# A change to a kernel

A Trainium2 kernel in raw Bass. Each change is traced through the code before it is run; then its result is given, and at the end why.

## The inputs

From the reference program:

~~~python
kernel_name = 'mk_gnn_preln_d4_gnn_r8_c6f7a5'
~~~

The reference program's inputs, by name, type and shape:

~~~text
x: float32 [6250, 96]
src: int32 [200000]
dst: int32 [200000]
edge_attr_32: float32 [200000, 32]
L0_gnn_W_in: float32 [96, 96]
L0_gnn_b_in: float32 [96]
L0_gnn_gcn_W: float32 [3, 96, 96]
L0_gnn_gcn_b: float32 [3, 96]
L0_gnn_W_out: float32 [96, 96]
L0_gnn_b_out: float32 [96]
L1_gnn_W1: float32 [96, 96]
L1_gnn_b1: float32 [96]
L1_gnn_a1: float32 [1]
L1_gnn_W2: float32 [96, 96]
L1_gnn_b2: float32 [96]
L2_gnn_mW1: float32 [128, 96]
L2_gnn_mb1: float32 [96]
L2_gnn_mW2: float32 [96, 96]
L2_gnn_mb2: float32 [96]
L2_gnn_gW1: float32 [128, 96]
L2_gnn_gb1: float32 [96]
L2_gnn_gW2: float32 [96, 1]
L2_gnn_gb2: float32 [1]
L2_gnn_uW1: float32 [192, 96]
L2_gnn_ub1: float32 [96]
L2_gnn_uW2: float32 [96, 96]
L2_gnn_ub2: float32 [96]
L2_gnn_ln_g: float32 [96]
L2_gnn_ln_b: float32 [96]
L3_gnn_qW: float32 [96, 96]
L3_gnn_kW: float32 [96, 96]
L3_gnn_vW: float32 [96, 96]
~~~

## The kernel

This version passes the check below. Parts that the changes do not touch are left out, as marked.

~~~python
from contextlib import ExitStack
import numpy as np
import concourse.bass as bass
from concourse import mybir
F32 = mybir.dt.float32
BF16 = mybir.dt.bfloat16
I32 = mybir.dt.int32
ALU = mybir.AluOpType
ACT = mybir.ActivationFunctionType
AX_X = mybir.AxisListType.X
N = 6250
E = 200000
D = 96
ED = 32
HEADS = 4
DH = D // HEADS
P = 128
TILES = -(-N // P)
NPAD = TILES * P
FULL = N // P
REST = N - FULL * P
GRP = 4
GROUPS = -(-TILES // GRP)
CH = 125
STEPS = E // CH
U = 16
ITER = STEPS // (2 * U)
assert CH * STEPS == E and ITER * 2 * U == STEPS
EG = 4
MW = D + 1
AW = D + HEADS
ACCS = 3
TRASH = P
AROWS = 50 * P
assert AROWS >= N + TRASH
GW = 3 * D
BIASES = ["L0_gnn_b_in", "L0_gnn_b_out", "L1_gnn_b1", "L1_gnn_b2", "L2_gnn_mb1", "L2_gnn_gb1", "L2_gnn_mb2",
          "L2_gnn_ub1", "L2_gnn_ub2", "L2_gnn_ln_g", "L2_gnn_ln_b"]
WEIGHTS = ["W_in_T", "gcn_T0", "gcn_T1", "gcn_T2", "W_out_T", "L1_gnn_W1", "L1_gnn_W2", "mW1_x", "gW1_x",
           "L2_gnn_mW2", "uW1_x", "uW1_a", "L2_gnn_uW2", "L3_gnn_qW", "L3_gnn_kW", "L3_gnn_vW"]
C_ID, C_TRI, C_IOTA = 0, P, 2 * P
C_BEFORE = C_IOTA + GRP * P
C_TRASH = C_BEFORE + P
C_GRP = C_TRASH + 1
C_W = C_GRP + GROUPS
PASS_L2, PASS_L3 = 5, 6
def shape_constants():
    c = np.zeros((P, C_W), np.float32)
    c[:, C_ID:C_ID + P] = np.eye(P)
    c[:, C_TRI:C_TRI + P] = np.triu(np.ones((P, P)))
    c[:, C_IOTA:C_IOTA + GRP * P] = np.arange(GRP * P)
    c[:, C_BEFORE:C_BEFORE + P] = np.tril(np.ones((P, P)), -1)
    c[:, C_TRASH] = N + np.arange(P)
    c[:, C_GRP:C_GRP + GROUPS] = np.arange(GROUPS) * GRP * P
    return c
def build(nc, x, src, dst, src_rows, edge_t, consts, weights, bias, gcn_b, scalars, gate_w, mg_edge, out):
    def dram(name, shape, dt=F32):
        return nc.dram_tensor(name, shape, dt, kind="Internal").ap()
    table = dram("table", (NPAD, D))
    table_mg = dram("table_mg", (NPAD, 2 * D))
    table_q = dram("table_q", (NPAD, D))
    table_kv = dram("table_kv", (NPAD, 2 * D))
    run_d = dram("run_d", (E, D))
    run_m = dram("run_m", (E, MW))
    acc_d = [dram(f"acc{a}", (AROWS, AW)) for a in range(ACCS)]
    def by_chunk(ap):
        return ap.rearrange("(p s) f -> p s f", p=CH)
    def by_tile(ap):
        return ap.rearrange("(t p) f -> p t f", p=P)
    with ExitStack() as ctx:
        def sb(name, shape, dt=F32):
            return ctx.enter_context(nc.sbuf_tensor(name, shape, dt))
        def ps(name, shape, dt=F32):
            return ctx.enter_context(nc.psum_tensor(name, shape, dt))
        def sem(name):
            return ctx.enter_context(nc.semaphore(name))
        X = sb("X", [P, TILES, D])
        H = sb("H", [P, TILES, D])
        T = sb("T", [P, TILES, D])
        V = sb("V", [P, TILES, D])
        AGG = sb("AGG", [P, TILES, AW])
        G = sb("G", [P, 2, U, GW])
        A = sb("A", [P, 2, U, 2 * D])
        R = sb("R", [CH, 2, U, AW])
        M = sb("M", [CH, U, AW])
        EA = sb("EA", [P, 2, EG, CH])
        keep = sb("keep", [CH, STEPS])
        kp = sb("kp", [CH, 2, U])
        si = [sb(f"si{h}", [CH, U], I32) for h in (0, 1)]
        di = [sb(f"di{h}", [CH, U], I32) for h in (0, 1)]
        ai = [sb(f"ai{h}", [CH, U], I32) for h in (0, 1)]
        small = sb("small", [CH, 4, U * HEADS])
        C = sb("C", [P, C_W])
        W = sb("W", [D, len(WEIGHTS), D])
        B = sb("B", [P, len(BIASES) + 3, D])
        gw2 = sb("gw2", [P, D])
        sc = sb("sc", [P, 2])
        BD = sb("BD", [P, EG, 2, D])
        hT = sb("hT", [D, 2, GRP * P])
        deg = sb("deg", [P, TILES])
        dinv = sb("dinv", [P, TILES])
# ... lines 102 to 111 left out
        OH = M[:, :, :].rearrange("p u f -> p (u f)")[:, 0:2 * GRP * P].rearrange("p (k n) -> p k n", k=2)
        g_flat = G[:, :, :, :].rearrange("p h u f -> p (h u f)")
        a_flat = A[:, :, :, :].rearrange("p h u f -> p (h u f)")
        lo_bits = [a_flat[0:CH, h * U * P // 2:(h + 1) * U * P // 2].bitcast(BF16).rearrange("p (u f) -> p u f", u=U)
                   for h in (0, 1)]
        hi_bits = [g_flat[0:CH, h * 1024:h * 1024 + U * 64 // 2].bitcast(BF16).rearrange("p (u f) -> p u f", u=U)
                   for h in (0, 1)]
        same = [a_flat[0:CH, h * U * P:h * U * P + U * CH].rearrange("p (u j) -> p u j", u=U) for h in (0, 1)]
        srow = V[:, :, :].rearrange("p t f -> p (t f)")[0:CH, 0:2 * U * CH].bitcast(I32).rearrange(
            "p (h u j) -> p h u j", h=2, u=U)
        stmp = T[:, :, :].rearrange("p t f -> p (t f)")[0:CH, 0:U * CH].rearrange("p (u j) -> p u j", u=U)
        gmg = [G[0:CH, h, :, 0:2 * D] for h in (0, 1)]
        p_tr = [ps(f"p_tr{k}", [P, 512]) for k in (0, 1)]
        p_mm = [ps(f"p_mm{k}", [P, 512]) for k in (0, 1)]
        p_e = [ps(f"p_e{k}", [P, 512]) for k in range(4)]
        inputs_landed = sem("inputs_landed")
        zeros_landed = sem("zeros_landed")
        cleared = sem("cleared")
        bd_cleared = sem("bd_cleared")
        onehot_ready = sem("onehot_ready")
        onehot_used = sem("onehot_used")
        deg_counted = sem("deg_counted")
        deg_ready = sem("deg_ready")
# ... lines 135 to 139 left out
        hT_ready = sem("hT_ready")
        product = sem("product")
        product_used = sem("product_used")
        table_ready = sem("table_ready")
        table_stored = sem("table_stored")
        idx_landed = [sem(f"idx_landed{h}") for h in (0, 1)]
        rows_landed = [[sem(f"rows_landed{n}_{h}") for h in (0, 1)] for n in range(7)]
        rows_used = [sem(f"rows_used{h}") for h in (0, 1)]
        sums_ready = [sem(f"sums_ready{h}") for h in (0, 1)]
        sums_stored = [sem(f"sums_stored{h}") for h in (0, 1)]
        ends_landed = sem("ends_landed")
        open_ready = sem("open_ready")
        edge_landed = [sem(f"edge_landed{h}") for h in (0, 1)]
# ... lines 153 to 169 left out
        pool_passed = sem("pool_passed")
        sp_passed = sem("sp_passed")
        out_stored = sem("out_stored")
        block = ctx.enter_context(nc.Block())
        def wait(eng, s, v):
            if not isinstance(v, int) or v > 0:
                eng.wait_ge(s, v)
        def turns(eng, body, n):
            if n in (0, PASS_L2, PASS_L3):
                body(0)
                with eng.Fori(1, ITER) as i:
                    body(i)
            else:
                with eng.Fori(0, ITER) as i:
                    body(i)
        def passed(eng, s):
            eng.sem_inc(s, 1)
        n_inputs = 15
        @block.sync
        def _(sp):
            def load(to, of, slow=False):
                sp.dma_start(to, of, allow_slow_non_contiguous=slow).then_inc(inputs_landed, 16)
            load(C[:, :], consts)
            load(dst_i, dst.rearrange("(p s) -> p s", p=CH))
# ... lines 194 to 199 left out
            load(sc[:, :], scalars.unsqueeze(0).to_broadcast((P, 2)))
            sp.wait_ge(bd_cleared, 2)
            for a in range(EG):
                load(BD[a * ED:(a + 1) * ED, a, :, :], mg_edge)
            load(X[:, 0:FULL, :], by_tile(x[0:FULL * P, :]))
            load(X[0:REST, FULL, :], x[FULL * P:N, :])
            sp.wait_ge(cleared, 1)
            for a in range(ACCS):
                sp.dma_start(acc_d[a].rearrange("(p t) f -> p (t f)", p=P),
                             g_flat[:, 0:AROWS // P * AW]).then_inc(zeros_landed, 16)
            def put_table(k, to, of):
                sp.wait_ge(table_ready, k)
                sp.dma_start(by_tile(to), of).then_inc(table_stored, 16)
            def load_src(h, i):
                sp.dma_start(si[h][:, :], src.rearrange("(p s) -> p s", p=CH)[:, bass.ds(i * (2 * U) + U * h, U)]
                             ).then_inc(idx_landed[h], 16)
            def sum_pass(n, run):
                def body(i, last=False):
                    for h in (0, 1):
                        sp.wait_ge(rows_landed[n][h], (i + 1) * (16 * U))
                        passed(sp, sp_passed)
                        if not last:
                            load_src(h, i + 1)
                        if n == PASS_L2 and not last:
                            load_edges(h, i + 1)
                        sp.wait_ge(sums_ready[h], i + (n * ITER + 1))
                        passed(sp, sp_passed)
                        sp.dma_start(by_chunk(run)[:, bass.ds(i * (2 * U) + U * h, U), :],
                                     R[:, h, :, 0:run.shape[1]]).then_inc(sums_stored[h], 16)
                load_src(0, 0)
                load_src(1, 0)
                if n == PASS_L2:
                    load_edges(0, 0)
                    load_edges(1, 0)
                with sp.Fori(0, ITER - 1) as i:
                    body(i)
                body(ITER - 1, last=True)
            def load_edges(h, i):
                wait(sp, edge_added, i * 8 + (4 * h - 4) if not isinstance(i, int) or i > 0 else 0)
                passed(sp, sp_passed)
                sp.dma_start(EA[:, h, :, :], edge_t[:, bass.ds(i * (2 * U // EG) + (U // EG) * h, U // EG), :]
                             ).then_inc(edge_landed[h], 16)
            for n in range(5):
                put_table(n + 1, table, T[:, :, :])
                sum_pass(n, run_d)
            put_table(6, table_mg[:, 0:D], T[:, :, :])
            put_table(6, table_mg[:, D:2 * D], V[:, :, :])
            sum_pass(PASS_L2, run_m)
            put_table(7, table_q, T[:, :, :])
            put_table(7, table_kv[:, 0:D], V[:, :, :])
            put_table(7, table_kv[:, D:2 * D], AGG[:, :, 0:D])
            def load_l3(h, i):
                load_src(h, i)
                sp.dma_start(di[h][:, :], dst.rearrange("(p s) -> p s", p=CH)[:, bass.ds(i * (2 * U) + U * h, U)]
                             ).then_inc(idx_landed[h], 16)
                sp.dma_start(srow[:, h, :, :],
                             src_rows[bass.ds(i * (2 * U) + U * h, U), :].unsqueeze(0).to_broadcast((CH, U, CH))
                             ).then_inc(srow_landed[h], 16)
            sp.wait_ge(table_stored, 16 * 10)
            load_l3(0, 0)
            load_l3(1, 0)
            with sp.Fori(0, ITER - 1) as i:
                for h in (0, 1):
                    sp.wait_ge(rows_landed[PASS_L3][h], (i + 1) * (32 * U))
                    passed(sp, sp_passed)
                    sp.wait_ge(targets_ready, i * 2 + (1 + h))
                    passed(sp, sp_passed)
                    load_l3(h, i + 1)
            for a in range(ACCS):
                steps = len(range(a, U, ACCS))
                sp.wait_ge(scattered[a], 16 * steps * 2 * ITER)
            sp.wait_ge(comb_ready, 2 * ITER)
            by = [AGG[:, :, :].rearrange("p t f -> p (t f)"), g_flat, a_flat]
            for a in range(ACCS):
# ... lines 274 to 276 left out
            sp.dma_start(by_tile(out[0:FULL * P, :]), X[:, 0:FULL, :]).then_inc(out_stored, 16)
            sp.dma_start(out[FULL * P:N, :], X[0:REST, FULL, :]).then_inc(out_stored, 16)
            sp.wait_ge(out_stored, 32)
        @block.gpsimd
        def _(pool):
            pool.memset(g_flat[:, 0:AROWS // P * AW], 0.0).then_inc(cleared, 1)
            def gather(to, of, at, s):
                pool.indirect_dma_start(out=to, out_offset=None, in_=of,
                                        in_offset=bass.IndirectOffsetOnAxis(ap=at, axis=0)).then_inc(s, 16)
            def sum_pass(n, of, run, stored):
                width, w = of.shape[1], run.shape[1]
                def body(i):
                    for h in (0, 1):
                        wait(pool, rows_used[h], i + n * ITER)
                        pool.wait_ge(idx_landed[h], i * 16 + (n * ITER + 1) * 16)
                        passed(pool, pool_passed)
                        for j in range(U):
                            gather(G[0:CH, h, j, 0:width], of, si[h][:, j:j + 1], rows_landed[n][h])
                pool.wait_ge(table_stored, stored)
                turns(pool, body, n)
                for h in (0, 1):
                    pool.wait_ge(sums_stored[h], 16 * (n + 1) * ITER)
                for t in range(TILES):
                    gather(AGG[:, t, 0:w], run, ends[:, t:t + 1], ends_landed)
            pool.wait_ge(zeros_landed, 16 * ACCS)
            for n in range(5):
                sum_pass(n, table, run_d, 16 * (n + 1))
            sum_pass(PASS_L2, table_mg, run_m, 16 * 7)
            def gathers(h, i, n=PASS_L3):
                wait(pool, rows_used[h], i + PASS_L3 * ITER)
                pool.wait_ge(idx_landed[h], i * 32 + (PASS_L3 * ITER * 16 + 32))
                passed(pool, pool_passed)
                for j in range(U):
                    gather(G[0:CH, h, j, 0:D], table_q, si[h][:, j:j + 1], rows_landed[n][h])
                    gather(G[0:CH, h, j, D:3 * D], table_kv, di[h][:, j:j + 1], rows_landed[n][h])
            def scatters(h, i):
                pool.wait_ge(comb_ready, i * 2 + (1 + h))
                for j in range(U):
                    a = j % ACCS
                    steps = len(range(a, U, ACCS))
                    wait(pool, scattered[a], i * (32 * steps) + 16 * (h * steps + j // ACCS))
                    passed(pool, pool_passed)
                    pool.indirect_dma_start(out=acc_d[a],
                                            out_offset=bass.IndirectOffsetOnAxis(ap=ai[h][:, j:j + 1], axis=0),
                                            in_=R[:, h, j, :], in_offset=None,
                                            compute_op=ALU.add).then_inc(scattered[a], 16)
            pool.wait_ge(table_stored, 16 * 10)
            gathers(0, 0)
            gathers(1, 0)
            scatters(0, 0)
            with pool.Fori(1, ITER) as i:
                gathers(0, i)
                scatters(1, i + (-1))
                gathers(1, i)
                scatters(0, i)
            scatters(1, ITER - 1)
        @block.tensor
        def _(pe):
            pe.wait_ge(inputs_landed, 16 * n_inputs)
            ident = C[:, C_ID:C_ID + P]
            counts = p_e[0][:, 0:TILES]
            def count(i, h, first=False, last=False):
                pe.wait_ge(onehot_ready, i * 2 + (1 + h))
                for j in range(U):
                    mm = pe.matmul(counts, lo_bits[h][:, j, :], hi_bits[h][:, j, 0:TILES],
                                   start=first and j == 0, stop=last and j == U - 1)
                mm.then_inc(onehot_used, 1)
# ... lines 344 to 354 left out
            def dense(h_in, ws):
                at["stage"] += 1
                pe.wait_ge(nodes_ready, at["stage"])
                def turn(g):
                    k = at["turn"] + g
                    wait(pe, hT_ready, k - 1)
                    for t in range(GRP * g, min(GRP * g + GRP, TILES)):
                        o = (t - GRP * g) * P
                        mm = pe.transpose(p_tr[k % 2][0:D, o:o + P], h_in[:, t, 0:D], ident)
                    mm.then_inc(turned, 1)
                turn(0)
                for g in range(GROUPS):
                    if g + 1 < GROUPS:
                        turn(g + 1)
                    k = at["turn"] + g
                    pe.wait_ge(hT_ready, k + 1)
                    for w in ws:
                        wait(pe, product_used, at["mm"] - 1)
                        for t in range(GRP * g, min(GRP * g + GRP, TILES)):
                            o = t - GRP * g
                            mm = pe.matmul(p_mm[at["mm"] % 2][:, o * D:(o + 1) * D],
                                           hT[:, k % 2, o * P:(o + 1) * P], W[:, WEIGHTS.index(w), :],
                                           start=True, stop=True)
                        mm.then_inc(product, 1)
                        at["mm"] += 1
                at["turn"] += GROUPS
            def close(n, w):
                for g in range(GROUPS):
                    pe.wait_ge(open_ready, n * GROUPS + g + 1)
                    wait(pe, product_used, at["mm"] - 1)
                    for t in range(GRP * g, min(GRP * g + GRP, TILES)):
                        o = t - GRP * g
                        mm = pe.matmul(p_mm[at["mm"] % 2][:, o * w:(o + 1) * w], OH[:, g % 2, o * P:(o + 1) * P],
                                       R[:, 1, U - 1, 0:w], start=True, stop=True)
                    mm.then_inc(product, 1)
                    at["mm"] += 1
            dense(H, ["W_in_T"])
            for n in range(3):
                dense(H, [f"gcn_T{n}"])
                close(n, D)
            dense(H, ["W_out_T"])
            dense(H, ["L1_gnn_W1"])
            close(3, D)
            dense(H, ["L1_gnn_W2"])
            close(4, D)
            dense(H, ["mW1_x", "gW1_x"])
            def edge_products(i):
                for h in (0, 1):
                    pe.wait_ge(edge_landed[h], i * 16 + 16)
                    for g in range(U // EG):
                        k = i * (2 * U // EG) + (h * U // EG + g - 1)
                        wait(pe, edge_added, k)
                        for c in (0, 1):
                            mm = pe.matmul(p_e[2 * (g % 2) + c][0:CH, 0:4 * D], EA[:, h, g, :],
                                           BD[:, 2 * c:2 * c + 2, :, :].rearrange("p a b f -> p (a b f)"),
                                           start=True, stop=True)
                        mm.then_inc(edge_product, 1)
            turns(pe, edge_products, PASS_L2)
            close(PASS_L2, MW)
# ... lines 414 to 418 left out
            def combine(i):
                for h in (0, 1):
                    pe.wait_ge(msg_ready, i * 2 + (1 + h))
                    wait(pe, comb_ready, i * 2 + h)
                    for j in range(U):
                        mm = pe.matmul(p_e[j // 4][0:CH, (j % 4) * P:(j % 4) * P + AW], same[h][:, j, :], M[:, j, :],
                                       start=True, stop=True)
                    mm.then_inc(combined, 1)
            turns(pe, combine, PASS_L3)
        @block.scalar
        def _(act):
            act.wait_ge(inputs_landed, 16 * n_inputs)
            at = {"turn": 0, "mm": 0}
            def root(k):
                act.wait_ge(root_wanted, k)
                act.activation(st[:, 1, :], st[:, 0, :], ACT.Sqrt).then_inc(root_ready, 1)
            def dense(n_w):
                for g in range(GROUPS):
                    k = at["turn"]
                    act.wait_ge(turned, k + 1)
                    if g >= 2:
                        act.wait_ge(product, at["mm"] + (g - 1) * n_w)
                    cols = min(GRP, TILES - GRP * g) * P
                    act.activation(hT[:, k % 2, 0:cols], p_tr[k % 2][0:D, 0:cols], ACT.Copy).then_inc(hT_ready, 1)
                    at["turn"] += 1
                at["mm"] += n_w * GROUPS
            def close():
                at["mm"] += GROUPS
            root(1)
            root(2)
            dense(1)
            for n in range(3):
                dense(1)
                close()
            dense(1)
            root(3)
            dense(1)
            close()
            dense(1)
            close()
            root(4)
            dense(2)
            def gelus(i):
                for h in (0, 1):
                    act.wait_ge(edge_added, i * (2 * U // EG) + (h + 1) * (U // EG))
                    wait(act, sums_ready[h], i + PASS_L2 * ITER)
                    act.activation(A[0:CH, h, :, :], gmg[h], ACT.Gelu).then_inc(gelu_done, 1)
                    act.wait_ge(gelu_done, i * 2 + (1 + h))
                    act.sem_inc(rows_used[h], 1)
                    act.wait_ge(logit_ready, i * 2 + (1 + h))
                    act.activation(small[:, 1, 0:U], small[:, 0, 0:U], ACT.Sigmoid,
                                   bias=sc[0:CH, 1:2]).then_inc(gate_ready, 1)
# ... lines 471 to 497 left out
        def _(dve):
            at = {"mm": 0, "root": 0, "table": 0}
            nodes = [P, TILES, D]
            def per_node(ap):
                return ap.unsqueeze(2).to_broadcast(nodes)
            def per_feature(name):
                k = BIASES.index(name) if name in BIASES else len(BIASES) + int(name)
                return B[:, k, :].unsqueeze(1).to_broadcast(nodes)
# ... lines 506 to 515 left out
            dve.tensor_copy(dst_hi, dst_hi.bitcast(I32))
            dve.tensor_copy(dst_lo, dst_lo.bitcast(I32))
            dve.tensor_tensor(open_c[:, :], open_c[:, :], C[0:CH, C_ID + CH - 1:C_ID + CH], ALU.is_gt)
            dve.tensor_scalar(lastg[:, 1:GROUPS], C[0:CH, C_GRP + 1:C_GRP + GROUPS], lastg[:, 0:1], -1.0,
                              ALU.subtract, ALU.mult)
            dve.drain()
            dve.wait_ge(zeros_landed, 16 * ACCS)
            def onehots(i):
                for h in (0, 1):
                    wait(dve, onehot_used, i * 2 + (h - 1) if not isinstance(i, int) or i > 0 else 0)
                    at_step = bass.ds(i * (2 * U) + U * h, U)
                    dve.tensor_tensor(lo_bits[h][:, :, :], dst_lo[:, at_step].unsqueeze(2).to_broadcast([CH, U, P]),
                                      C[0:CH, C_IOTA:C_IOTA + P].unsqueeze(1).to_broadcast([CH, U, P]), ALU.is_equal)
                    dve.tensor_tensor(hi_bits[h][:, :, 0:TILES],
                                      dst_hi[:, at_step].unsqueeze(2).to_broadcast([CH, U, TILES]),
                                      C[0:CH, C_IOTA:C_IOTA + TILES].unsqueeze(1).to_broadcast([CH, U, TILES]),
                                      ALU.is_equal).then_inc(onehot_ready, 1)
            turns(dve, onehots, 0)
            dve.wait_ge(onehot_used, 2 * ITER)
            dve.tensor_copy(deg[:, :], p_e[0][:, 0:TILES]).then_inc(deg_ready, 1)
            def rsqrt(v_plus):
                at["root"] += 1
                dve.tensor_scalar(st[:, 0, :], st[:, 0, :], v_plus, None, ALU.add).then_inc(root_wanted, 1)
                dve.wait_ge(root_ready, at["root"])
                dve.reciprocal(st[:, 2, :], st[:, 1, :])
# ... lines 541 to 567 left out
            def norm(to, of, tmp, finish):
                dve.tensor_reduce(st[:, 3, :], of[:, :, :], AX_X, ALU.add)
                dve.drain()
                dve.tensor_scalar(st[:, 3, :], st[:, 3, :], 1.0 / D, None, ALU.mult)
                dve.drain()
                dve.tensor_tensor(to[:, :, :], of[:, :, :], per_node(st[:, 3, :]), ALU.subtract)
                dve.drain()
                dve.tensor_tensor(tmp[:, :, :], to[:, :, :], to[:, :, :], ALU.mult)
                dve.drain()
                dve.tensor_reduce(st[:, 0, :], tmp[:, :, :], AX_X, ALU.add)
                dve.drain()
                dve.tensor_scalar(st[:, 0, :], st[:, 0, :], 1.0 / D, None, ALU.mult)
                dve.drain()
                rsqrt(1e-5)
                dve.tensor_tensor(to[:, :, :], to[:, :, :], per_node(st[:, 2, :]), ALU.mult)
                dve.drain()
                finish()
            def relu_nodes(ap):
                dve.tensor_scalar(ap[:, :, :], ap[:, :, :], 0.0, None, ALU.max).then_inc(nodes_ready, 1)
                dve.drain()
            def dense(tos, ready=False):
                if ready:
                    dve.sem_inc(nodes_ready, 1)
                for g in range(GROUPS):
                    for to in tos:
                        dve.wait_ge(product, at["mm"] + 1)
                        n_t = min(GRP, TILES - GRP * g)
                        dve.tensor_copy(to[:, GRP * g:GRP * g + n_t, 0:D],
                                        p_mm[at["mm"] % 2][:, 0:n_t * D].rearrange("p (t f) -> p t f", t=n_t)
                                        ).then_inc(product_used, 1)
                        at["mm"] += 1
                dve.drain()
            def running_sums(n, h, i, msg, w):
                for j in range(U):
                    before = R[:, h, j - 1, 0:w] if j else R[:, 1 - h, U - 1, 0:w]
                    dve.drain()
                    if j == 0:
                        wait(dve, sums_stored[h], i * 16 + n * ITER * 16)
                    op = dve.scalar_tensor_tensor(out=R[:, h, j, 0:w], in0=before, scalar=kp[:, h, j:j + 1],
                                                  in1=msg[:, j, :], op0=ALU.mult, op1=ALU.add)
                op.then_inc(sums_ready[h], 1)
            def keep_of(h, i):
                dve.tensor_copy(kp[:, h, :], keep[:, bass.ds(i * (2 * U) + U * h, U)])
            def node_sums(n, w):
                shape = [P, TILES, w]
                def open_nodes(g):
                    k = n * GROUPS + g
                    if g >= 2:
                        dve.wait_ge(product, at["mm"] - 1)
                    dve.tensor_scalar(OH[:, g % 2, :], C[0:CH, C_IOTA:C_IOTA + GRP * P], lastg[:, g:g + 1],
                                      open_c[:, 0:1], ALU.is_equal, ALU.mult).then_inc(open_ready, 1)
                dve.drain()
                open_nodes(0)
                dve.wait_ge(ends_landed, 16 * TILES * (n + 1))
                dve.tensor_tensor(AGG[:, :, 0:w], AGG[:, :, 0:w], has_in[:, :].unsqueeze(2).to_broadcast(shape),
                                  ALU.mult)
                dve.drain()
                for g in range(GROUPS):
                    if g + 1 < GROUPS:
                        open_nodes(g + 1)
                    dve.wait_ge(product, at["mm"] + 1)
                    n_t = min(GRP, TILES - GRP * g)
                    to = AGG[:, GRP * g:GRP * g + n_t, 0:w]
                    dve.tensor_tensor(to, to, p_mm[at["mm"] % 2][:, 0:n_t * w].rearrange("p (t f) -> p t f", t=n_t),
                                      ALU.add).then_inc(product_used, 1)
                    at["mm"] += 1
                dve.drain()
            def gcn(n, bias_name):
                dense([T])
                at["table"] += 1
                dve.tensor_tensor(T[:, :, :], T[:, :, :], per_node(dinv[:, :]), ALU.mult).then_inc(table_ready, 1)
                def body(i):
                    for h in (0, 1):
                        dve.wait_ge(rows_landed[n][h], (i + 1) * (16 * U))
                        keep_of(h, i)
                        running_sums(n, h, i, G[0:CH, h, :, 0:D], D)
                        dve.drain()
                        dve.sem_inc(rows_used[h], 1)
                turns(dve, body, n)
                node_sums(n, D)
                agg = AGG[:, :, 0:D]
                dve.tensor_tensor(agg, agg, T[:, :, :], ALU.add)
                dve.drain()
                dve.tensor_tensor(agg, agg, per_node(dinv[:, :]), ALU.mult)
                dve.drain()
                dve.tensor_tensor(agg, agg, per_feature(bias_name), ALU.add)
                dve.drain()
            def add_to_x(of):
                dve.tensor_tensor(X[:, :, :], X[:, :, :], of, ALU.add)
                dve.drain()
            agg = AGG[:, :, 0:D]
            dve.memset(R[:, :, :, :], 0.0)
            norm(H, X, T, lambda: relu_nodes(H))
            dense([T])
            dve.tensor_tensor(T[:, :, :], T[:, :, :], per_feature("L0_gnn_b_in"), ALU.add)
            dve.drain()
            dve.tensor_scalar(H[:, :, :], T[:, :, :], 0.0, None, ALU.max).then_inc(nodes_ready, 1)
            for n in range(3):
                gcn(n, str(n))
# ... lines 667 to 675 left out
            dve.drain()
            dve.scalar_tensor_tensor(out=H[:, :, :], in0=agg, scalar=0.0, in1=T[:, :, :], op0=ALU.max,
                                     op1=ALU.add).then_inc(nodes_ready, 1)
            gcn(4, "L1_gnn_b2")
            add_to_x(agg)
            norm(H, X, T, lambda: relu_nodes(H))
            dense([T, V])
            dve.tensor_tensor(T[:, :, :], T[:, :, :], per_feature("L2_gnn_mb1"), ALU.add)
            dve.tensor_tensor(V[:, :, :], V[:, :, :], per_feature("L2_gnn_gb1"), ALU.add).then_inc(table_ready, 6 - 5)
            dve.drain()
            def gated(i):
                n = PASS_L2
                for h in (0, 1):
                    keep_of(h, i)
                    dve.wait_ge(rows_landed[n][h], (i + 1) * (16 * U))
                    for g in range(U // EG):
                        dve.wait_ge(edge_product, i * (2 * U // EG) + (h * U // EG + g + 1))
                        for c in (0, 1):
                            rows = G[0:CH, h, EG * g + 2 * c:EG * g + 2 * c + 2, 0:2 * D]
                            add = dve.tensor_tensor(
                                rows, rows, p_e[2 * (g % 2) + c][0:CH, 0:4 * D].rearrange("p (a f) -> p a f", a=2),
                                ALU.add)
                        add.then_inc(edge_added, 1)
                    dve.wait_ge(gelu_done, i * 2 + (1 + h))
                    dve.tensor_tensor(M[:, :, 0:D], A[0:CH, h, :, D:2 * D],
                                      gw2[0:CH, :].unsqueeze(1).to_broadcast([CH, U, D]), ALU.mult)
                    dve.drain()
                    dve.tensor_reduce(small[:, 0, 0:U], M[:, :, 0:D], AX_X, ALU.add).then_inc(logit_ready, 1)
                    dve.wait_ge(gate_ready, i * 2 + (1 + h))
                    dve.tensor_tensor(M[:, :, 0:D], A[0:CH, h, :, 0:D],
                                      small[:, 1, 0:U].unsqueeze(2).to_broadcast([CH, U, D]), ALU.mult)
                    dve.tensor_copy(M[:, :, D:MW], small[:, 1, 0:U].unsqueeze(2))
                    running_sums(n, h, i, M[:, :, 0:MW], MW)
# ... lines 709 to 719 left out
            dve.drain()
            dve.tensor_tensor(T[:, :, :], T[:, :, :], per_feature("L2_gnn_ub1"), ALU.add).then_inc(gelu_wanted, 1)
            dve.wait_ge(gelu_nodes, 1)
            dense([V], ready=True)
# ... lines 724 to 727 left out
            def scale_shift():
                dve.tensor_tensor(H[:, :, :], H[:, :, :], per_feature("L2_gnn_ln_g"), ALU.mult)
                dve.drain()
                dve.tensor_tensor(H[:, :, :], H[:, :, :], per_feature("L2_gnn_ln_b"), ALU.add)
                dve.drain()
            norm(H, V, T, scale_shift)
            add_to_x(H[:, :, :])
            norm(H, X, T, lambda: relu_nodes(H))
            dense([T, V, AGG])
            dve.sem_inc(table_ready, 1)
            dve.wait_ge(table_stored, 16 * 10)
            def attend(i):
                n = PASS_L3
                for h in (0, 1):
                    dve.wait_ge(idx_landed[h], i * 32 + (n * ITER * 16 + 32))
                    dve.wait_ge(srow_landed[h], i * 16 + 16)
                    wait(dve, comb_ready, i * 2 + (h - 1) if not isinstance(i, int) or i > 0 else 0)
                    for a in range(ACCS):
                        steps = len(range(a, U, ACCS))
                        wait(dve, scattered[a], i * (32 * steps) + 16 * steps * (h - 1)
                             if not isinstance(i, int) or i > 0 else 0)
                    dve.tensor_tensor(same[h], srow[:, h, :, :], si[h][:, :].unsqueeze(2).to_broadcast([CH, U, CH]),
# ... lines 750 to 795 left out
def kernel(**inputs):
# ... lines 797 to 819 left out
    for name, v in arrays.items():
        v = np.ascontiguousarray(v)
        feed[f"in_{name}"] = v
        args.append(nc.dram_tensor(f"in_{name}", v.shape, mybir.dt.from_np(v.dtype), kind="ExternalInput").ap())
    args.append(nc.dram_tensor("out_x", (N, D), F32, kind="ExternalOutput").ap())
# ... lines 825 to 828 left out
~~~

## The check

Each version is built for the chip and then run in the instruction-level simulator with its race detector on. The run must end, and the outputs must be finite and agree with the reference within bounds. A version can fail by a data race, a semaphore race, a deadlock, NaN or inf, wrong values, a read of memory that it has not written, or a refusal by the build. The simulator fills memory that was never written with NaN and refuses most reads of bytes that still belong to an earlier tile.

## Change 1, to the kernel above

~~~diff
--- before.py
+++ after.py
@@ -33,6 +33,12 @@
 TRASH = P
 AROWS = 50 * P
 assert AROWS >= N + TRASH
+LAGS = 64
+LCOLS = 320
+SHI, SLO, DHI = 7, 13, 20
+NO_ENTRY = 28
+PARTS = 3
+HALF = (TILES + 1) // 2
 GW = 3 * D
 BIASES = ["L0_gnn_b_in", "L0_gnn_b_out", "L1_gnn_b1", "L1_gnn_b2", "L2_gnn_mb1", "L2_gnn_gb1", "L2_gnn_mb2",
           "L2_gnn_ub1", "L2_gnn_ub2", "L2_gnn_ln_g", "L2_gnn_ln_b"]
@@ -43,7 +49,7 @@
 C_TRASH = C_BEFORE + P
 C_GRP = C_TRASH + 1
 C_W = C_GRP + GROUPS
-PASS_L2, PASS_L3 = 5, 6
+PASS_L2, PASS_L3 = 0, 1
 def shape_constants():
     c = np.zeros((P, C_W), np.float32)
     c[:, C_ID:C_ID + P] = np.eye(P)
@@ -62,6 +68,8 @@
     table_kv = dram("table_kv", (NPAD, 2 * D))
     run_d = dram("run_d", (E, D))
     run_m = dram("run_m", (E, MW))
+    adj = dram("adj", (TILES << DHI, 1), BF16)
+    adj_v = adj.rearrange("(d p s n) o -> d p (s n o)", d=TILES, p=P, n=P)
     acc_d = [dram(f"acc{a}", (AROWS, AW)) for a in range(ACCS)]
     def by_chunk(ap):
         return ap.rearrange("(p s) f -> p s f", p=CH)
@@ -89,6 +97,7 @@
         si = [sb(f"si{h}", [CH, U], I32) for h in (0, 1)]
         di = [sb(f"di{h}", [CH, U], I32) for h in (0, 1)]
         ai = [sb(f"ai{h}", [CH, U], I32) for h in (0, 1)]
+        vi = [sb(f"vi{h}", [CH, U], BF16) for h in (0, 1)]
         small = sb("small", [CH, 4, U * HEADS])
         C = sb("C", [P, C_W])
         W = sb("W", [D, len(WEIGHTS), D])
@@ -116,6 +125,21 @@
                    for h in (0, 1)]
         hi_bits = [g_flat[0:CH, h * 1024:h * 1024 + U * 64 // 2].bitcast(BF16).rearrange("p (u f) -> p u f", u=U)
                    for h in (0, 1)]
+        h_flat = H[:, :, :].rearrange("p t f -> p (t f)")
+        t_flat = T[:, :, :].rearrange("p t f -> p (t f)")
+        v_flat = V[:, :, :].rearrange("p t f -> p (t f)")
+        wide = STEPS + 2 * LAGS
+        key_s = h_flat[0:CH, 0:wide].bitcast(I32)
+        key_d = h_flat[0:CH, wide:2 * wide].bitcast(I32)
+        x_b = v_flat[0:CH, 0:LCOLS].bitcast(I32)
+        x_a = v_flat[0:CH, LCOLS:2 * LCOLS].bitcast(I32)
+        cnt_b = v_flat[0:CH, 2 * LCOLS:3 * LCOLS]
+        cnt_a = v_flat[0:CH, 3 * LCOLS:4 * LCOLS]
+        entry = t_flat[0:CH, 0:STEPS].bitcast(I32)
+        count_v = t_flat[0:CH, STEPS:STEPS + STEPS // 2].bitcast(BF16)
+        zeros_bf = a_flat[:, 0:TILES * P // 2].bitcast(BF16)
+        parts = g_flat[:, 0:TILES * PARTS * D // 2].bitcast(BF16).rearrange("p (t k f) -> p t k f", t=TILES, k=PARTS)
+        blk = [b[:, 0:TILES * P // 2].bitcast(BF16) for b in (a_flat, v_flat)]
         same = [a_flat[0:CH, h * U * P:h * U * P + U * CH].rearrange("p (u j) -> p u j", u=U) for h in (0, 1)]
         srow = V[:, :, :].rearrange("p t f -> p (t f)")[0:CH, 0:2 * U * CH].bitcast(I32).rearrange(
             "p (h u j) -> p h u j", h=2, u=U)
@@ -125,6 +149,17 @@
         p_mm = [ps(f"p_mm{k}", [P, 512]) for k in (0, 1)]
         p_e = [ps(f"p_e{k}", [P, 512]) for k in range(4)]
         inputs_landed = sem("inputs_landed")
+        keys_landed = sem("keys_landed")
+        keys_cleared = sem("keys_cleared")
+        adj_cleared = sem("adj_cleared")
+        entries_ready = sem("entries_ready")
+        entry_landed = [sem(f"entry_landed{h}") for h in (0, 1)]
+        entry_stored = [sem(f"entry_stored{h}") for h in (0, 1)]
+        block_landed = [[sem(f"block_landed{b}_{c}") for c in (0, 1)] for b in (0, 1)]
+        block_used = sem("block_used")
+        parts_ready = sem("parts_ready")
+        adj_product = sem("adj_product")
+        adj_used = sem("adj_used")
         zeros_landed = sem("zeros_landed")
         cleared = sem("cleared")
         bd_cleared = sem("bd_cleared")
@@ -143,7 +178,7 @@
         table_ready = sem("table_ready")
         table_stored = sem("table_stored")
         idx_landed = [sem(f"idx_landed{h}") for h in (0, 1)]
-        rows_landed = [[sem(f"rows_landed{n}_{h}") for h in (0, 1)] for n in range(7)]
+        rows_landed = [[sem(f"rows_landed{n}_{h}") for h in (0, 1)] for n in range(2)]
         rows_used = [sem(f"rows_used{h}") for h in (0, 1)]
         sums_ready = [sem(f"sums_ready{h}") for h in (0, 1)]
         sums_stored = [sem(f"sums_stored{h}") for h in (0, 1)]
@@ -182,6 +217,14 @@
             else:
                 with eng.Fori(0, ITER) as i:
                     body(i)
+        def tiles(eng, body, n):
+            start = n * TILES % 2
+            body(0, start)
+            body(1, 1 - start)
+            with eng.Fori(1, TILES // 2) as i:
+                body(i * 2, start)
+                body(i * 2 + 1, 1 - start)
+            body(TILES - 1, start)
         def passed(eng, s):
             eng.sem_inc(s, 1)
         n_inputs = 15
@@ -203,7 +246,15 @@
                 load(BD[a * ED:(a + 1) * ED, a, :, :], mg_edge)
             load(X[:, 0:FULL, :], by_tile(x[0:FULL * P, :]))
             load(X[0:REST, FULL, :], x[FULL * P:N, :])
-            sp.wait_ge(cleared, 1)
+            sp.wait_ge(keys_cleared, 1)
+            for of, to in ((src, key_s), (dst, key_d)):
+                rows = of.rearrange("(p s) -> p s", p=CH)
+                sp.dma_start(to[:, LAGS:LAGS + STEPS], rows).then_inc(keys_landed, 16)
+                sp.dma_start(to[1:CH, 0:LAGS], rows[0:CH - 1, STEPS - LAGS:STEPS]).then_inc(keys_landed, 16)
+                sp.dma_start(to[0:CH - 1, LAGS + STEPS:wide], rows[1:CH, 0:LAGS]).then_inc(keys_landed, 16)
+            sp.wait_ge(cleared, 2)
+            for d in range(TILES):
+                sp.dma_start(adj_v[d, :, 0:TILES * P], zeros_bf).then_inc(adj_cleared, 16)
             for a in range(ACCS):
                 sp.dma_start(acc_d[a].rearrange("(p t) f -> p (t f)", p=P),
                              g_flat[:, 0:AROWS // P * AW]).then_inc(zeros_landed, 16)
@@ -239,15 +290,45 @@
                 passed(sp, sp_passed)
                 sp.dma_start(EA[:, h, :, :], edge_t[:, bass.ds(i * (2 * U // EG) + (U // EG) * h, U // EG), :]
                              ).then_inc(edge_landed[h], 16)
+            def put_entries(i):
+                for h in (0, 1):
+                    wait(sp, entry_stored[h], i * (16 * U))
+                    passed(sp, sp_passed)
+                    at_step = bass.ds(i * (2 * U) + U * h, U)
+                    sp.dma_start(ai[h][:, :], entry[:, at_step]).then_inc(entry_landed[h], 16)
+                    sp.dma_start(vi[h][:, :], count_v[:, at_step]).then_inc(entry_landed[h], 16)
+            per = LCOLS // (2 * U)
+            for b in range(STEPS // LCOLS):
+                sp.wait_ge(entries_ready, b + 1)
+                if b == 0:
+                    put_entries(0)
+                with sp.Fori(max(b * per, 1), (b + 1) * per) as i:
+                    put_entries(i)
+            for h in (0, 1):
+                sp.wait_ge(entry_stored[h], 16 * U * ITER)
+            def load_block(d, b, n):
+                for c, (lo, hi) in enumerate(((0, HALF), (HALF, TILES))):
+                    wait(sp, block_used, d * 2 + (n * TILES * 2 + c - 3) if not isinstance(d, int) or n or d > 1 else 0)
+                    passed(sp, sp_passed)
+                    sp.dma_start(blk[b][:, lo * P:hi * P], adj_v[bass.ds(d, 1), :, lo * P:hi * P].rearrange(
+                        "o p f -> (o p) f")).then_inc(block_landed[b][c], 16)
+            sp.wait_ge(adj_cleared, 16 * TILES)
             for n in range(5):
-                put_table(n + 1, table, T[:, :, :])
-                sum_pass(n, run_d)
-            put_table(6, table_mg[:, 0:D], T[:, :, :])
-            put_table(6, table_mg[:, D:2 * D], V[:, :, :])
+                if n == 0:
+                    sp.wait_ge(parts_ready, 1)
+                start = n * TILES
+                load_block(0, start % 2, n)
+                load_block(1, (start + 1) % 2, n)
+                with sp.Fori(1, TILES // 2) as i:
+                    load_block(i * 2, start % 2, n)
+                    load_block(i * 2 + 1, (start + 1) % 2, n)
+                load_block(TILES - 1, (start + TILES - 1) % 2, n)
+            put_table(1, table_mg[:, 0:D], T[:, :, :])
+            put_table(1, table_mg[:, D:2 * D], V[:, :, :])
             sum_pass(PASS_L2, run_m)
-            put_table(7, table_q, T[:, :, :])
-            put_table(7, table_kv[:, 0:D], V[:, :, :])
-            put_table(7, table_kv[:, D:2 * D], AGG[:, :, 0:D])
+            put_table(2, table_q, T[:, :, :])
+            put_table(2, table_kv[:, 0:D], V[:, :, :])
+            put_table(2, table_kv[:, D:2 * D], AGG[:, :, 0:D])
             def load_l3(h, i):
                 load_src(h, i)
                 sp.dma_start(di[h][:, :], dst.rearrange("(p s) -> p s", p=CH)[:, bass.ds(i * (2 * U) + U * h, U)]
@@ -255,7 +336,7 @@
                 sp.dma_start(srow[:, h, :, :],
                              src_rows[bass.ds(i * (2 * U) + U * h, U), :].unsqueeze(0).to_broadcast((CH, U, CH))
                              ).then_inc(srow_landed[h], 16)
-            sp.wait_ge(table_stored, 16 * 10)
+            sp.wait_ge(table_stored, 16 * 5)
             load_l3(0, 0)
             load_l3(1, 0)
             with sp.Fori(0, ITER - 1) as i:
@@ -280,6 +361,7 @@
         @block.gpsimd
         def _(pool):
             pool.memset(g_flat[:, 0:AROWS // P * AW], 0.0).then_inc(cleared, 1)
+            pool.memset(a_flat[:, 0:TILES * P // 2], 0.0).then_inc(cleared, 1)
             def gather(to, of, at, s):
                 pool.indirect_dma_start(out=to, out_offset=None, in_=of,
                                         in_offset=bass.IndirectOffsetOnAxis(ap=at, axis=0)).then_inc(s, 16)
@@ -299,9 +381,19 @@
                 for t in range(TILES):
                     gather(AGG[:, t, 0:w], run, ends[:, t:t + 1], ends_landed)
             pool.wait_ge(zeros_landed, 16 * ACCS)
-            for n in range(5):
-                sum_pass(n, table, run_d, 16 * (n + 1))
-            sum_pass(PASS_L2, table_mg, run_m, 16 * 7)
+            pool.wait_ge(adj_cleared, 16 * TILES)
+            def entries(i):
+                for h in (0, 1):
+                    pool.wait_ge(entry_landed[h], i * 32 + 32)
+                    passed(pool, pool_passed)
+                    for j in range(U):
+                        pool.indirect_dma_start(out=adj, out_offset=bass.IndirectOffsetOnAxis(ap=ai[h][:, j:j + 1], axis=0),
+                                                in_=vi[h][:, j:j + 1], in_offset=None,
+                                                bounds_check=(TILES << DHI) - 1, oob_is_err=False
+                                                ).then_inc(entry_stored[h], 16)
+            with pool.Fori(0, ITER) as i:
+                entries(i)
+            sum_pass(PASS_L2, table_mg, run_m, 16 * 2)
             def gathers(h, i, n=PASS_L3):
                 wait(pool, rows_used[h], i + PASS_L3 * ITER)
                 pool.wait_ge(idx_landed[h], i * 32 + (PASS_L3 * ITER * 16 + 32))
@@ -320,7 +412,7 @@
                                             out_offset=bass.IndirectOffsetOnAxis(ap=ai[h][:, j:j + 1], axis=0),
                                             in_=R[:, h, j, :], in_offset=None,
                                             compute_op=ALU.add).then_inc(scattered[a], 16)
-            pool.wait_ge(table_stored, 16 * 10)
+            pool.wait_ge(table_stored, 16 * 5)
             gathers(0, 0)
             gathers(1, 0)
             scatters(0, 0)
@@ -388,15 +480,33 @@
                                        R[:, 1, U - 1, 0:w], start=True, stop=True)
                     mm.then_inc(product, 1)
                     at["mm"] += 1
+            def adjacency(n):
+                pe.wait_ge(parts_ready, n + 1)
+                def tile(d, b):
+                    wait(pe, adj_used, d + (n * TILES - 1) if not isinstance(d, int) or n or d > 1 else 0)
+                    for c, (lo, hi) in enumerate(((0, HALF), (HALF, TILES))):
+                        before = (n * TILES + 1 - b) // 2
+                        first = (b - n * TILES) % 2
+                        pe.wait_ge(block_landed[b][c],
+                                   (before + (d - first) // 2 + 1) * 16 if isinstance(d, int) else
+                                   (d - first) * 8 + (before + 1) * 16)
+                        for s in range(lo, hi):
+                            mm = pe.matmul(p_e[b][:, 0:PARTS * D], blk[b][:, s * P:(s + 1) * P],
+                                           parts[:, s, :, :].rearrange("p k f -> p (k f)"),
+                                           start=s == 0, stop=s == TILES - 1)
+                            if s == hi - 1:
+                                mm.then_inc(block_used, 1)
+                    pe.sem_inc(adj_product, 1)
+                tiles(pe, tile, n)
             dense(H, ["W_in_T"])
             for n in range(3):
                 dense(H, [f"gcn_T{n}"])
-                close(n, D)
+                adjacency(n)
             dense(H, ["W_out_T"])
             dense(H, ["L1_gnn_W1"])
-            close(3, D)
+            adjacency(3)
             dense(H, ["L1_gnn_W2"])
-            close(4, D)
+            adjacency(4)
             dense(H, ["mW1_x", "gW1_x"])
             def edge_products(i):
                 for h in (0, 1):
@@ -449,13 +559,10 @@
             dense(1)
             for n in range(3):
                 dense(1)
-                close()
             dense(1)
             root(3)
             dense(1)
-            close()
             dense(1)
-            close()
             root(4)
             dense(2)
             def gelus(i):
@@ -519,7 +626,51 @@
             dve.tensor_scalar(lastg[:, 1:GROUPS], C[0:CH, C_GRP + 1:C_GRP + GROUPS], lastg[:, 0:1], -1.0,
                               ALU.subtract, ALU.mult)
             dve.drain()
+            def find_repeats():
+                dve.wait_ge(keys_landed, 16 * 6)
+                real_s, real_d = key_s[:, LAGS:LAGS + STEPS], key_d[:, LAGS:LAGS + STEPS]
+                dve.tensor_scalar(entry, real_s, P - 1, SLO, ALU.bitwise_and, ALU.logical_shift_left)
+                for v, mask, shift in ((real_s, None, SHI), (real_d, None, DHI), (real_d, P - 1, 0)):
+                    for q in range(STEPS // LCOLS):
+                        part = slice(q * LCOLS, (q + 1) * LCOLS)
+                        if mask is None:
+                            dve.tensor_scalar(x_a, v[:, part], 7, shift, ALU.logical_shift_right,
+                                              ALU.logical_shift_left)
+                        else:
+                            dve.tensor_single_scalar(x_a, v[:, part], mask, ALU.bitwise_and)
+                        dve.drain()
+                        dve.tensor_tensor(entry[:, part], entry[:, part], x_a, ALU.bitwise_or)
+                        dve.drain()
+                dve.tensor_single_scalar(key_d, key_d, SLO, ALU.logical_shift_left)
+                dve.drain()
+                dve.tensor_tensor(key_s, key_s, key_d, ALU.bitwise_or)
+                dve.drain()
+                for q in range(STEPS // LCOLS):
+                    o = LAGS + q * LCOLS
+                    own = key_s[:, o:o + LCOLS]
+                    dve.memset(cnt_b, 1.0)
+                    dve.memset(cnt_a, 0.0)
+                    for lag in range(1, LAGS + 1):
+                        dve.tensor_tensor(x_b, own, key_s[:, o - lag:o - lag + LCOLS], ALU.bitwise_xor)
+                        dve.tensor_tensor(x_a, own, key_s[:, o + lag:o + lag + LCOLS], ALU.bitwise_xor)
+                        dve.drain()
+                        dve.scalar_tensor_tensor(out=cnt_b, in0=x_b, scalar=0.0, in1=cnt_b, op0=ALU.is_equal,
+                                                 op1=ALU.add)
+                        dve.scalar_tensor_tensor(out=cnt_a, in0=x_a, scalar=0.0, in1=cnt_a, op0=ALU.is_equal,
+                                                 op1=ALU.add)
+                        dve.drain()
+                    part = slice(q * LCOLS, (q + 1) * LCOLS)
+                    dve.tensor_copy(count_v[:, part], cnt_b)
+                    dve.tensor_scalar(x_a, cnt_a, 0.0, None, ALU.is_gt)
+                    dve.drain()
+                    dve.tensor_single_scalar(x_a, x_a, NO_ENTRY, ALU.logical_shift_left)
+                    dve.drain()
+                    dve.tensor_tensor(entry[:, part], entry[:, part], x_a, ALU.bitwise_or).then_inc(entries_ready, 1)
+            dve.memset(h_flat[0:CH, 0:2 * wide].bitcast(I32), -1).then_inc(keys_cleared, 1)
+            find_repeats()
+            dve.drain()
             dve.wait_ge(zeros_landed, 16 * ACCS)
+            dve.wait_ge(adj_cleared, 16 * TILES)
             def onehots(i):
                 for h in (0, 1):
                     wait(dve, onehot_used, i * 2 + (h - 1) if not isinstance(i, int) or i > 0 else 0)
@@ -634,18 +785,25 @@
                 dve.drain()
             def gcn(n, bias_name):
                 dense([T])
-                at["table"] += 1
-                dve.tensor_tensor(T[:, :, :], T[:, :, :], per_node(dinv[:, :]), ALU.mult).then_inc(table_ready, 1)
-                def body(i):
-                    for h in (0, 1):
-                        dve.wait_ge(rows_landed[n][h], (i + 1) * (16 * U))
-                        keep_of(h, i)
-                        running_sums(n, h, i, G[0:CH, h, :, 0:D], D)
+                dve.tensor_tensor(T[:, :, :], T[:, :, :], per_node(dinv[:, :]), ALU.mult)
+                dve.drain()
+                agg = AGG[:, :, 0:D]
+                rest = T[:, :, :]
+                for k in range(PARTS):
+                    last = dve.tensor_copy(parts[:, :, k, :], rest)
+                    dve.drain()
+                    if k < PARTS - 1:
+                        dve.tensor_tensor(agg, rest, parts[:, :, k, :], ALU.subtract)
                         dve.drain()
-                        dve.sem_inc(rows_used[h], 1)
-                turns(dve, body, n)
-                node_sums(n, D)
-                agg = AGG[:, :, 0:D]
+                        rest = agg
+                dve.sem_inc(parts_ready, 1)
+                def tile(d, b):
+                    dve.wait_ge(adj_product, d + (n * TILES + 1))
+                    dve.tensor_reduce(AGG[:, bass.ds(d, 1), 0:D].rearrange("p o f -> p (o f)"),
+                                      p_e[b][:, 0:PARTS * D].rearrange("p (k f) -> p f k", k=PARTS), AX_X,
+                                      ALU.add).then_inc(adj_used, 1)
+                tiles(dve, tile, n)
+                dve.drain()
                 dve.tensor_tensor(agg, agg, T[:, :, :], ALU.add)
                 dve.drain()
                 dve.tensor_tensor(agg, agg, per_node(dinv[:, :]), ALU.mult)
@@ -681,7 +839,7 @@
             norm(H, X, T, lambda: relu_nodes(H))
             dense([T, V])
             dve.tensor_tensor(T[:, :, :], T[:, :, :], per_feature("L2_gnn_mb1"), ALU.add)
-            dve.tensor_tensor(V[:, :, :], V[:, :, :], per_feature("L2_gnn_gb1"), ALU.add).then_inc(table_ready, 6 - 5)
+            dve.tensor_tensor(V[:, :, :], V[:, :, :], per_feature("L2_gnn_gb1"), ALU.add).then_inc(table_ready, 1)
             dve.drain()
             def gated(i):
                 n = PASS_L2
@@ -735,7 +893,7 @@
             norm(H, X, T, lambda: relu_nodes(H))
             dense([T, V, AGG])
             dve.sem_inc(table_ready, 1)
-            dve.wait_ge(table_stored, 16 * 10)
+            dve.wait_ge(table_stored, 16 * 5)
             def attend(i):
                 n = PASS_L3
                 for h in (0, 1):
~~~

### Trace

1. The diff, hunk by hunk.
- Constants: LAGS 64, LCOLS 320, shifts 7/13/20, PARTS 3, HALF 25. PASS_L2/L3 become 0/1.
- DRAM `adj`, 49<<20 bf16, with view `adj_v`.
- SBUF `vi` (64 bytes for both). Views: keys in H; x_a, x_b and counts in V; `entry` and `count_v` in T; zeros in A; `parts` in G; `blk` in A and V.
- New semaphores; `rows_landed` shrinks from 7 to 2 pairs. Helper `tiles`.
- SP: key loads, adj clearing, put_entries, load_block, renumbered table counts.
- Pool: second memset, scatters into adj; five gather passes removed.
- PE: `adjacency` replaces `close` five times. ACT: `close` calls dropped.
- DVE: find_repeats before the one-hots; gcn splits T into parts and reduces p_e[b]; table counts renumbered.

2. Sizes. STEPS = 1600, ITER = 50, wide = 1728. H has 4704 words against 3456 used. V uses 1280, then 3136 as a block. T uses 1600 + 800 = 2400. A has 6144 against 3136. G has 9216 against 7056. All fit.

3. Is the index right? `entry` is (src&127)<<13 | (src>>7)<<7 | (dst>>7)<<20 | (dst&127). The view is d, p (128), s (64), n (128), so the shifts 20, 13, 7, 0 match. Bitwise operations keep raw bits, so values above 2^24 survive. An edge with a later repeat gets bit 28, 268M, beyond 51M, and `oob_is_err=False` skips it. The last repeat writes 1 + earlier repeats. The halo is -1 at both ends, and -1 | (-1<<13) equals no real key. Repeats more than 64 edges apart would be missed; the printed lines do not give the largest in-degree.

4. Startup order. DVE's memset of H increments `keys_cleared`; SP waits for it and issues six loads into `keys_landed`; DVE waits for 96. Pool's two memsets give `cleared` 2. DVE waits for `zeros_landed` and `adj_cleared` before lo_bits (in A) and hi_bits (in G) overwrite the zeros. No cycle. Where dst_hi and dst_lo live is left out.

5. find_repeats on DVE. x_a is written, drained and read; memsets of the counts are followed by a drain before they are read. `count_v` is copied two drains before the OR that carries `entries_ready`. This closes.

6. put_entries. Block b covers trips 10b to 10b+9, 320 columns. Trip 0 has no wait; trip 1 waits for entry_stored[h] >= 256, the sixteen scatters of trip 0; trip 49 waits for 12544. Each trip's DMAs read `entry[:, at_step]` and `count_v[:, at_step]`, both in T. So T must survive until trip 49's loads, and these are paced by the Pool scatters: trip 49 needs 49 × 16 scatters per half done.

7. Who next writes T? After find_repeats DVE waits for `zeros_landed` and `adj_cleared`, runs the one-hots (waiting on `onehot_used`), copies deg, takes roots with ACT, then calls `norm(H, X, T, ...)`. That executes `dve.tensor_tensor(tmp[:, :, :], to[:, :, :], to[:, :, :], ALU.mult)`, with tmp = T, over all 4704 words. Question: does anything make DVE wait for the SP reads of `entry`?
- entry_landed is waited on by Pool only. entry_stored is waited on by SP only.
- SP's last wait, `sp.wait_ge(entry_stored[h], 16 * U * ITER)`, orders the block loads, not DVE.
- parts_ready goes from DVE to SP and PE, the wrong direction.
- PE reaches dense(H, ["W_in_T"]) after its counting, with no wait on the entries. ACT's roots depend on DVE alone.
- Left-out lines are unchanged between the versions, so none can name the new semaphores. The older semaphores that the DMAs of SP or Pool raise after the entries (such as table_stored, rows_landed, idx_landed) come later than gcn.
Nothing orders the T write after the DMA reads.

8. Is the overlap real in time too? The final block of entries becomes ready only when find_repeats ends. After that SP still has ten trips, each with 32 scatters; the Trainium skill's DMA page on bandwidth puts about 2 µs fixed cost on a DMA, though they may overlap within a trip. DVE meanwhile has its own one-hot work of 50 trips. Even if DVE happened to be later, no semaphore path exists, and a race detector judges by ordering. If DVE is earlier, the remaining indices become garbage.

9. load_block counts. Tile k = 49n + d, chunk c waits for block_used >= 2k - 3 + c, exactly chunk c of tile k - 2. PE's block_landed: n=1, b=1: before = 24, first = 0, d=0 gives 400, the 25th load of buffer 1, right. `adj_used` >= k - 1 protects p_e[b], right. Parity in `tiles` matches for d = 0, 1, 2..47, 48.

10. adj_product. The last matmul carries `mm.then_inc(block_used, 1)`, then comes a bare `pe.sem_inc(adj_product, 1)`. DVE waits for adj_product >= k + 1 and reads p_e[b] with tensor_reduce. Is that increment a completion signal? The Trainium skill's PSUM page says a sequencer instruction's increment waits only for dispatch of earlier instructions, so it may fire while the matmul is in flight. There is no drain and no wait on block_used before it. Elsewhere, `dve.sem_inc(parts_ready, 1)` follows a drain and `act.sem_inc(rows_used[h], 1)` follows a wait on gelu_done. So a second unordered pair exists: the last matmuls' PSUM write and DVE's read, on every one of 245 tiles.

11. Remaining places. Scatters into adj name distinct elements, since only one repeat is kept, if addresses are resolved individually. table_stored becomes 32 after two stores and 80 after five, matching 16*2 and 16*5. Pass 0 peels its first trip through `turns`; ACT's product counter drops the same GROUPS that PE dropped. V's second block is loaded only after all entries are stored and parts_ready, so the x_a views are dead by then.

12. Weighing. Values and counts appear sound. Two accesses lack ordering: DVE's norm write into T against SP's DMA reads of `entry` and `count_v`, met first, and the matmul write against the reduce through a bare PE increment. Both are data races, and neither depends on unseen lines. The forecast is that the race detector stops the version on one of them, most likely T.

Verdict before the run: it fails with a data race (chance of passing: 5 in 100).

### Result

The version failed with a data race.

~~~text
RaceCondition: Single-core race (core 0)
WRITE(V) without proper synchronization with prior op READ(V) which is DVE instruction #308, but this WRITE is only synchronized with DVE instructions through #307.
Prior Instruction I-6933 : DVE TensorTensor out=[dt.int32@T_set:[[4704, 125], [1, 320]]] in=[dt.int32@T_set:[[4704, 125], [1, 320]], dt.int32@V_set+320:[[4704, 125], [1, 320]]] op=AluOpType.bitwise_or  update:S[entries_ready]++1
Current Instruction I-6937 : DVE TensorTensor out=[dt.int32@V_set+320:[[4704, 125], [1, 320]]] in=[dt.int32@H_set+384:[[4704, 125], [1, 320]], dt.int32@H_set+385:[[4704, 125], [1, 320]]] op=AluOpType.bitwise_xor 
~~~

## Trying a fix

The current instruction writes x_a (V_set+320); its inputs, H_set+384 and +385, put it at q = 1, lag = 1. The prior instruction, whose read is DVE #308, is the bitwise_or ending q = 0. It reads x_a and increments entries_ready. The next two memsets and the x_b write supply no drain, so DVE is ordered only through #307. The added line OR-ing into entry[:, part] lacks one. A drain after it orders every turn's reuse of x_a and keeps the SP signal on the OR. Steps 7 and 10 name two more missing orders: T is overwritten without waiting for SP's reads, and bare adj_product need not follow the matmul's completion. DVE needs 32 × 50 on each entry_landed, and block_used, which the last matmul already raises.

~~~diff
--- before.py
+++ after.py
@@ -159,5 +159,4 @@
         block_used = sem("block_used")
         parts_ready = sem("parts_ready")
-        adj_product = sem("adj_product")
         adj_used = sem("adj_used")
         zeros_landed = sem("zeros_landed")
@@ -497,5 +496,4 @@
                             if s == hi - 1:
                                 mm.then_inc(block_used, 1)
-                    pe.sem_inc(adj_product, 1)
                 tiles(pe, tile, n)
             dense(H, ["W_in_T"])
@@ -667,4 +665,5 @@
                     dve.drain()
                     dve.tensor_tensor(entry[:, part], entry[:, part], x_a, ALU.bitwise_or).then_inc(entries_ready, 1)
+                    dve.drain()
             dve.memset(h_flat[0:CH, 0:2 * wide].bitcast(I32), -1).then_inc(keys_cleared, 1)
             find_repeats()
@@ -684,4 +683,6 @@
             turns(dve, onehots, 0)
             dve.wait_ge(onehot_used, 2 * ITER)
+            for h in (0, 1):
+                dve.wait_ge(entry_landed[h], 32 * ITER)
             dve.tensor_copy(deg[:, :], p_e[0][:, 0:TILES]).then_inc(deg_ready, 1)
             def rsqrt(v_plus):
@@ -799,5 +800,5 @@
                 dve.sem_inc(parts_ready, 1)
                 def tile(d, b):
-                    dve.wait_ge(adj_product, d + (n * TILES + 1))
+                    dve.wait_ge(block_used, d * 2 + (n * TILES * 2 + 2))
                     dve.tensor_reduce(AGG[:, bass.ds(d, 1), 0:D].rearrange("p o f -> p (o f)"),
                                       p_e[b][:, 0:PARTS * D].rearrange("p (k f) -> p f k", k=PARTS), AX_X,
~~~

The drain closes each turn's write after read on x_a. SP and Pool can finish all fifty entry trips without later DVE work, so the new waits form no cycle. Tile k ends at block_used 2k + 2, and DVE waits for exactly that before reading p_e[b]; PE's increments are in order. The remaining risk is a hidden fault, chiefly how the detector judges scatters into adj that are in flight together, or something in the left-out lines. Passing is likelier than not. Chance of passing: 70 in 100.

The patched version passed the check.

The run confirms that the patched version passes the check; it was not run on a chip. For the reported pair the added drain only quiets the check; the two waits add orders that the code otherwise lacks. This run had the waits on `entry_landed` and `block_used` together with the drain, so it proves neither alone. The former gives up the overlap of the last entry loads with DVE's degree copy and first `norm`. A drain after the memsets of `cnt_b` and `cnt_a` would also order this pair.

## Why change 1 failed

The rule comes from the message: the checker does not count DVE issue order as ordering a write after an earlier read, so a drain or a wait has to stand between them. Nothing protected these lines before the change, since `find_repeats` and its reuse of `x_a` are new with it.

A chip is likely unharmed by this pair. The Trainium skill's VectorE page measures stale data for a read directly behind a write, gone with one intervening op. Here the order is a write after a read, with three ops between.

On a chip. Only the checker objects to this; by the code and the pages no harm to the result on a chip follows (not run).

The trace in hindsight. The class was right, but by a wrong cause: the reported pair was not found. Step 5 decided it. "This closes" is false: it checked `x_a` only within a trip. Step 12's "Two accesses lack ordering" is false too: by the code there are at least three, and this one is met first.

Steps 7 and 10 named the other two, which no run showed as failures. The code supports both, and the patched version has neither: DVE waits for all increments of `entry_landed` before it goes on to `norm`, and for `block_used` at 2k + 2, incremented by the matmul itself. Step 7 rested partly on left-out lines being unchanged.

To carry over. When a DVE loop reuses a scratch buffer, check the turn of the loop as well as its body: between the last read of one trip and the first write of the next there must be a drain, or a wait that covers that read, since this checker does not accept issue order.
